# A change to a kernel

A Trainium2 kernel in Tile for eight cores. Each change is traced through the code before it is run; then its result is given, and at the end why.

## The inputs

From the reference program:

~~~python
kernel_name = 'mk_prb_d1_jaxref_r8_ab3586'
~~~

The reference program's inputs, by name, type and shape, before any split over the cores:

~~~text
L0_attn_input_seq_embs: bfloat16 [1, 2048, 256]
L0_attn_Wq: bfloat16 [256, 256]
L0_attn_Wk: bfloat16 [256, 256]
L0_attn_Wv: bfloat16 [256, 256]
L0_ffn_w_ln1: bfloat16 [256]
L0_ffn_wq: bfloat16 [256, 256]
L0_ffn_bq: bfloat16 [256]
L0_ffn_wk: bfloat16 [256, 256]
L0_ffn_bk: bfloat16 [256]
L0_ffn_wv: bfloat16 [256, 256]
L0_ffn_bv: bfloat16 [256]
L0_ffn_wo: bfloat16 [256, 256]
L0_ffn_w_ln2: bfloat16 [256]
L0_ffn_w_router: bfloat16 [256, 8]
L0_ffn_w_gate_e: bfloat16 [8, 256, 176]
L0_ffn_w_up_e: bfloat16 [8, 256, 176]
L0_ffn_w_down_e: bfloat16 [8, 176, 256]
L0_ffn_w_sh_gate: bfloat16 [256, 704]
L0_ffn_w_sh_up: bfloat16 [256, 704]
L0_ffn_w_sh_down: bfloat16 [704, 256]
L0_ffn_w_sh_eg: bfloat16 [256, 1]
~~~

## The kernel

This version passes the check below.

~~~python
import contextlib
import numpy as np
import ml_dtypes
import concourse.bass as bass
from concourse.kernels.custom_comms.mesh import tile_mesh_allgather_device
from concourse import mybir
F32 = mybir.dt.float32
BF = mybir.dt.bfloat16
FH = mybir.dt.float16
I32 = mybir.dt.int32
A = mybir.AluOpType
ACT = mybir.ActivationFunctionType
AX = mybir.AxisListType
RG = [list(range(8))]
EB = 82.0
def input_shard_spec():
    return {}
def _consts():
    inv = 1.0 / 1000000.0 ** (np.arange(0, 16, 2, dtype=np.float64) / 16)
    ang = np.arange(2048, dtype=np.float64)[:, None] * inv[None, :]
    ang = np.concatenate([ang, ang], 1)
    cos, sin = np.cos(ang), np.sin(ang)
    sgn = np.where(np.arange(16) < 8, -1.0, 1.0)[None, :]
    rt = np.concatenate([cos * 0.25, sin * sgn * 0.25, cos, sin * sgn], 1)
    mA = np.zeros((16, 16))
    for dp in range(16):
        for h in range(16):
            if h < 15 - dp:
                mA[dp, h] = -30000.0
    sel9 = np.zeros((9, 17 * 128))
    for c in range(2112):
        sel9[min(c // 176, 8), c] = 1
    ks = np.zeros((128, 132))
    ks[0, [0, 64]] = 1.0
    ks[1, [32, 96]] = 1.0
    ks[:, 128] = 1.002 / 2
    ks[:, 129] = 1.0
    ks[[0, 32, 64, 96], 129] = 0.0
    ks[0:2, 0:128] *= 1.006 / 4
    return dict(
        ks=np.concatenate([np.eye(128), ks], 1).astype(np.float32),
        rt=rt.astype(np.float16),
        ident=np.eye(128).astype(np.float16),
        mA=np.tile(mA.reshape(1, 256), (128, 1)).astype(np.float16),
        sel9=sel9.astype(np.float16),
    )
def kernel(tc, ins, outs):
    nc = tc.nc
    out = outs[0]
    I = {k.replace("L0_ffn_", "").replace("L0_attn_", "a_"): v[tuple([slice(None)] * len(v.shape))] for k, v in ins.items()}
    x = I["a_input_seq_embs"]
    C = {k: nc.inline_tensor(v, name="cst_" + k) for k, v in _consts().items()}
    V, S, G, T, SP = nc.vector, nc.scalar, nc.gpsimd, nc.tensor, nc.sync
    with contextlib.ExitStack() as st:
        st.enter_context(tc.block(schedule_with_timeline_sim=True))
        sb = st.enter_context(tc.sbuf_pool(name="sb", bufs=1))
        wk = st.enter_context(tc.sbuf_pool(name="wk", bufs=2))
        pp = st.enter_context(tc.sbuf_pool(name="pp", bufs=6))
        ps_s = st.enter_context(tc.psum_pool(name="ps_s", bufs=3))
        ps_a = st.enter_context(tc.psum_pool(name="ps_a", bufs=1))
        ps_m = st.enter_context(tc.psum_pool(name="ps_m", bufs=1))
        def t_(shape, dt, name, pool=sb, **k):
            return pool.tile(shape, dt, name=name, **k)
        def psm(dt=F32, n=512):
            return ps_m.tile([128, n], dt, name="m", tag="m")
        def pss(dt=F32, n=512):
            return ps_s.tile([128, 2, n], dt, name="s", tag="s")
        avb = ps_a.tile([128, 512], F32, name="avb")
        av = avb[:, 0:256]
        pid = SP.partition_id()
        xo = t_([128, 2, 256], BF, "xo")
        rt = t_([128, 2, 64], FH, "rt")
        xv = x[0].rearrange("(t n) c -> n t c", t=2)
        SP.dma_start(out=xo[:], in_=xv[bass.ds(pid * 128, 128)])
        rv = C["rt"][:, :].rearrange("(t n) c -> n t c", t=2)
        SP.dma_start(out=rt[:], in_=rv[bass.ds(pid * 128, 128)])
        wst = t_([128, 2, 768], BF, "wst")
        bia = t_([128, 512], BF, "bia")
        def ldw(i, n):
            S.dma_start(out=wst[:, :, 256 * i:256 * i + 256], in_=I[n].rearrange("(t p) c -> p t c", p=128))
        idt = t_([128, 128], FH, "idt")
        S.dma_start(out=idt[:], in_=C["ident"][:, :])
        identh = idt[:]
        wln1 = t_([128, 2], BF, "wln1")
        S.dma_start(out=wln1[:], in_=I["w_ln1"].rearrange("(t p) -> p t", p=128))
        ldw(0, "wq")
        ldw(1, "wk")
        ldw(2, "wv")
        mskA = t_([128, 256], FH, "mskA")
        maskA = mskA[:]
        kst = t_([128, 260], F32, "kst")
        identf, ksel, ksel1 = kst[:, 0:128], kst[0:2, 128:256], kst[:, 257:258]
        S.dma_start(out=kst[:], in_=C["ks"][:, :])
        for i, n in enumerate(["bq", "bk"]):
            SP.dma_start(out=bia[:, 256 * i:256 * i + 256], in_=I[n].unsqueeze(0).to_broadcast([128, 256]))
        SP.dma_start(out=mskA[:], in_=C["mA"][:, :])
        wA = t_([128, 3, 2, 256], BF, "wA")
        for i, n in enumerate(["a_Wq", "a_Wk", "a_Wv"]):
            SP.dma_start(out=wA[:, i, :, :], in_=I[n].rearrange("(t p) c -> p t c", p=128))
        wo = t_([128, 2, 256], BF, "wo")
        SP.dma_start(out=wo[:], in_=I["wo"].rearrange("(s p) c -> p s c", p=128))
        wln2 = t_([128, 2], BF, "wln2")
        SP.dma_start(out=wln2[:], in_=I["w_ln2"].rearrange("(t p) -> p t", p=128))
        wr = t_([128, 2, 9], BF, "wr")
        SP.dma_start(out=wr[:, :, 0:8], in_=I["w_router"].rearrange("(t p) e -> p t e", p=128))
        SP.dma_start(out=wr[:, :, 8:9], in_=I["w_sh_eg"].rearrange("(t p) e -> p t e", p=128))
        bvT = t_([128, 2], BF, "bvT")
        SP.dma_start(out=bvT[:], in_=I["bv"].rearrange("(t p) -> p t", p=128))
        sel9 = t_([9, 17 * 128], FH, "sel9")
        SP.dma_start(out=sel9[:], in_=C["sel9"][:, :])
        qa = [t_([128, 1024], FH, f"qa{t}") for t in range(2)]
        ka = [t_([128, 1024], FH, f"ka{t}") for t in range(2)]
        qf = [t_([128, 1024], FH, f"qf{t}") for t in range(2)]
        vext = [t_([128, 8, 64], BF, f"vext{t}") for t in range(2)]
        vsend = [t_([128, 8, 2, 32], BF, f"vsend{t}") for t in range(2)]
        qkp = [t_([128, 8, 2, 2, 32], FH, f"qkp{t}") for t in range(2)]
        eb = t_([128, 1], F32, "eb")
        for t in range(2):
            V.memset(qkp[t][:], 0.0)
            V.memset(qkp[t][:, :, 1, :, 0:1], -1.0)
            G.memset(vsend[t][:, :, :, 16:32], 0.0)
            G.memset(vsend[t][:, :, :, 16:17], 1.0)
        kbm = [t_([2, 16], F32, f"kbm{t}") for t in range(2)]
        kmat = [t_([128, 8], F32, f"kmat{t}") for t in range(2)]
        kpad = t_([128, 2, 272], FH, "kpad")
        vpad = t_([128, 2, 272], FH, "vpad")
        G.memset(kpad[:], 0.0)
        G.memset(vpad[:], 0.0)
        def rsqrt(y, v, shape, pool):
            V.tensor_scalar(y.bitcast(I32), v.bitcast(I32), -0.5, 1597463007.0, A.mult, A.add)
            a = pool.tile(shape, F32, name="rsa", tag="rsa")
            for _ in range(2):
                V.tensor_tensor(out=a[:], in0=v, in1=y, op=A.mult)
                V.scalar_tensor_tensor(out=a[:], in0=a[:], scalar=-0.5, in1=y, op0=A.mult, op1=A.mult)
                V.scalar_tensor_tensor(out=y, in0=a[:], scalar=1.5, in1=y, op0=A.add, op1=A.mult)
        pwr = t_([128, 1], F32, "pwr")
        G.memset(pwr[:], -0.5)
        s6 = t_([128, 2, 6], F32, "s6")
        mv = t_([128, 2, 2], F32, "mv")
        xc = t_([128, 2, 256], FH, "xc")
        vs = t_([128, 2, 2], F32, "vs")
        sd = t_([128, 2, 2], F32, "sd")
        rr = t_([128, 2, 2], F32, "rr")
        for t in range(2):
            V.bn_stats(s6[:, t, :], xo[:, t, :])
            V.bn_aggr(mv[:, t, :], s6[:, t, :])
            V.tensor_scalar(xc[:, t, :], xo[:, t, :], mv[:, t, 0:1], None, A.subtract)
            V.tensor_scalar(vs[:, t, 0:1], mv[:, t, 1:2], 1.0 + 1e-6, 1e-11, A.mult, A.add)
            V.tensor_scalar(vs[:, t, 1:2], mv[:, t, 1:2], 1e-5, None, A.add)
            S.activation(sd[:, t, :], vs[:, t, :], ACT.Sqrt)
            V.reciprocal(rr[:, t, :], sd[:, t, :])
        w1f = t_([128, 2], F32, "w1f")
        V.tensor_copy(w1f[:], wln1[:])
        w2f = t_([128, 2], F32, "w2f")
        G.tensor_copy(w2f[:], wln2[:])
        hT = t_([128, 2, 2, 128], FH, "hT")
        def project(t):
            pt = pss(FH, 1024)
            for kt in range(2):
                T.transpose(pt[:, kt, 0:128], xc[:, t, 128 * kt:128 * kt + 128], identh)
            for kt in range(2):
                V.tensor_scalar(hT[:, t, kt, :], pt[:, kt, 0:128], w1f[:, kt:kt + 1], None, A.mult)
            pj = pss()
            for x_ in (1, 0):
                for kt in range(2):
                    T.matmul(pj[:, x_, 0:256], lhsT=hT[:, t, kt, :], rhs=wst[:, kt, 256 * x_:256 * x_ + 256],
                             start=kt == 0, stop=kt == 1)
            pv = psm()
            for kt in range(2):
                T.matmul(pv[:, 0:256], lhsT=hT[:, t, kt, :], rhs=wst[:, kt, 512:768], start=kt == 0, stop=kt == 1)
            qk = wk.tile([128, 2, 16, 16], FH, name="qk")
            rtv = rt[:, t, :].rearrange("p (x s e) -> p x s e", x=2, s=2)
            t1 = wk.tile([128, 2, 16, 16], FH, name="t1")
            t2 = wk.tile([128, 2, 16, 16], FH, name="t2")
            sqs = wk.tile([128, 2, 16, 16], F32, name="sqs")
            n2 = wk.tile([128, 2, 16], F32, name="n2")
            for x_ in (1, 0):
                V.scalar_tensor_tensor(out=qk[:, x_].rearrange("p h d -> p (h d)"), in0=pj[:, x_, 0:256], scalar=rr[:, t, 0:1],
                                       in1=bia[:, 256 * x_:256 * x_ + 256], op0=A.mult, op1=A.add)
                S.activation(sqs[:, x_].rearrange("p h d -> p (h d)"), qk[:, x_].rearrange("p h d -> p (h d)"), ACT.Square)
                for hf in range(2):
                    (V, G)[x_].tensor_tensor(out=t2[:, x_, :, 8 * hf:8 * hf + 8], in0=qk[:, x_, :, 8 - 8 * hf:16 - 8 * hf],
                                             in1=rtv[:, x_, 1, 8 * hf:8 * hf + 8].unsqueeze(1).to_broadcast([128, 16, 8]),
                                             op=A.mult)
            V.tensor_tensor(out=t1[:], in0=qk[:], in1=rtv[:, :, 0, :].unsqueeze(2).to_broadcast([128, 2, 16, 16]), op=A.mult)
            kn = wk.tile([128, 16], F32, name="kn")
            qn = qkp[t][:, :, 0, :, 0]
            if t == 0:
                V.tensor_reduce(n2[:, 1, :], sqs[:, 1], axis=AX.X, op=A.add)
                S.activation(kn[:], n2[:, 1, :], ACT.Sqrt)
                V.tensor_reduce(n2[:, 0, :], sqs[:, 0], axis=AX.X, op=A.add)
                S.activation(qn, n2[:, 0, :].rearrange("p (s e) -> p s e", e=2), ACT.Sqrt)
            else:
                for x_ in (1, 0):
                    V.tensor_reduce(n2[:, x_, :], sqs[:, x_], axis=AX.X, op=A.add)
                ny = wk.tile([128, 2, 16], F32, name="ny")
                G.tensor_scalar(ny[:].bitcast(I32), n2[:].bitcast(I32), 0.5, 532487669.0, A.mult, A.add)
                nr = wk.tile([128, 2, 16], F32, name="nr")
                V.reciprocal(nr[:], ny[:])
                G.tensor_tensor(out=nr[:], in0=n2[:], in1=nr[:], op=A.mult)
                G.tensor_tensor(out=ny[:], in0=ny[:], in1=nr[:], op=A.add)
                G.tensor_scalar(kn[:], ny[:, 1, :], 0.5, None, A.mult)
                G.tensor_scalar(qn, ny[:, 0, :].rearrange("p (s e) -> p s e", e=2), 0.5, None, A.mult)
            S.activation(vsend[t][:, :, :, 0:16], pv[:, 0:256].rearrange("p (s h d) -> p s h d", s=8, h=2), ACT.Copy,
                         scale=rr[:, t, 0:1])
            if t == 0:
                warm = t_([128, 1], F32, "warm")
                S.activation(warm[:], n2[:, 0, 0:1], ACT.Exp, scale=0.0)
                V.tensor_scalar(eb[:], warm[:], EB, None, A.mult)
            for x_ in range(2):
                V.tensor_tensor(out=qkp[t][:, :, x_, :, 1:17],
                                in0=t1[:, x_].rearrange("p (s e) d -> p s e d", e=2),
                                in1=t2[:, x_].rearrange("p (s e) d -> p s e d", e=2), op=A.add)
            yield
            kT = pss()[:, 0, :]
            T.transpose(kT[0:16, 0:128], kn[:], identf)
            kmx = wk.tile([16, 1], F32, name="kmx")
            V.tensor_reduce(kmx[:], kT[0:16, 0:128], axis=AX.X, op=A.max)
            pq = psm(FH, 1024)
            for i in range(8):
                T.transpose(pq[:, 128 * i:128 * i + 128], qkp[t][:, i].rearrange("p x e d -> p (x e d)"), identh)
            qkT = t_([128, 8, 128], FH, f"qkT{t}")
            S.activation(qkT[:, 0:4, :].rearrange("p i n -> p (i n)"), pq[:, 0:512], ACT.Copy)
            V.tensor_copy(qkT[:, 4:8, :].rearrange("p i n -> p (i n)"), pq[:, 512:1024])
            with tc.collective(replica_groups=RG, shared_outs=[kbm[t][:, 0:8], qa[t][0:64, :], ka[t][0:64, :], vext[t][:]],
                               sems=3) as cc:
                s0, s1, s2 = cc.sems
                n0 = cc.remote_dma_broadcast_einops(kbm[t][:, 0:8].rearrange("e (r n) -> e r n", n=1), kmx[:], remote_sem=s0,
                                                    rearrange="R (S e) n -> S e R n")
                n = 0
                for x_ in range(2):
                    n += cc.remote_dma_broadcast_einops((qa, ka)[x_][t][0:64, :].rearrange("p (r n) -> p r n", r=8),
                                                        qkT[64 * x_:64 * x_ + 64], remote_sem=s1, rearrange="R p S n -> S p R n")
                n2_ = cc.remote_dma_broadcast_einops(vext[t][:], vsend[t][:].rearrange("p s h f -> p s (h f)"),
                                                     remote_sem=s2, rearrange="R p S f -> S p R f")
                cc.wait_inc(s0, n0, acquire=[kbm[t][:, 0:8]])
                cc.wait_inc(s1, n, acquire=[qa[t][0:64, :], ka[t][0:64, :]])
                cc.wait_inc(s2, n2_, acquire=[vext[t][:]])
            yield
        def shifts(t):
            V.tensor_tensor_scan(kbm[t][:, 8:16], kbm[t][:, 0:8], kbm[t][:, 0:8], kbm[0][:, 15:16] if t else 0.0, A.max, A.max)
            pk = pss()[:, 0, :]
            T.matmul(pk[:, 0:8], lhsT=ksel, rhs=kbm[t][:, 8:16], start=True, stop=True)
            S.activation(kmat[t][:], pk[:, 0:8], ACT.Identity, bias=ksel1)
        wg = t_([128, 2, 2112], BF, "wg")
        wu = t_([128, 2, 2112], BF, "wu")
        wd = t_([128, 17, 256], BF, "wd")
        def load_experts(part):
            def gate(*regions):
                if part:
                    for r_ in regions:
                        G.tensor_copy(r_, vext[part - 1][0:r_.shape[0], 0, 0:1])
            def routed(w, n, kt):
                gate(w[:, kt, 0:1])
                SP.dma_start(out=w[:, kt, 0:1408].rearrange("p (e i) -> p e i", e=8),
                             in_=I[n][:, 128 * kt:128 * kt + 128, :].rearrange("e p i -> p e i"))
            def shared(w, n):
                gate(w[:, 0, 1408:1409])
                SP.dma_start(out=w[:, :, 1408:2112], in_=I[n].rearrange("(t p) i -> p t i", p=128))
            if part == 0:
                routed(wg, "w_gate_e", 0)
                shared(wg, "w_sh_gate")
            elif part == 1:
                routed(wg, "w_gate_e", 1)
                shared(wu, "w_sh_up")
            else:
                routed(wu, "w_up_e", 0)
                routed(wu, "w_up_e", 1)
                gate(wd[:, 0, 0:1], wd[:, 11, 0:1], wd[0:64, 16, 0:1])
                SP.dma_start(out=wd[:, 0:11, :], in_=I["w_down_e"].rearrange("e i h -> (e i) h").rearrange("(t p) h -> p t h", p=128))
                SP.dma_start(out=wd[:, 11:16, :], in_=I["w_sh_down"][0:640, :].rearrange("(t p) h -> p t h", p=128))
                SP.dma_start(out=wd[0:64, 16, :], in_=I["w_sh_down"][640:704, :])
        load_experts(0)
        def prep(c):
            t, lc = c // 2, 512 * (c % 2)
            for b in range(4 * (c % 2), 4 * (c % 2) + 4):
                o, i_, k_ = qf[t][0:64, 128 * b:128 * b + 128], qa[t][0:64, 128 * b:128 * b + 128], kmat[t][0:64, b:b + 1]
                if c == 0 and b < 2:
                    S.activation(o, i_, ACT.Copy, scale=k_)
                else:
                    V.tensor_scalar(o, i_, k_, None, A.mult)
            if c:
                SP.dma_start(out=qf[t][64:128, lc:lc + 512], in_=qf[t][0:64, lc:lc + 512])
            if c % 2 == 0:
                SP.dma_start(out=ka[t][64:128, :], in_=ka[t][0:64, :])
        pcap = t_([128, 128], BF, "pcap")
        G.memset(pcap[:], 3.0e38)
        G.affine_select(out=pcap[:], in_=pcap[:], pattern=[[1, 128]], compare_op=A.is_ge, fill=0.0, base=0,
                        channel_multiplier=-1)
        csend = [t_([128, 8, 2, 32], F32, f"csend{t}") for t in range(2)]
        crecv = [t_([128, 16, 32], F32, f"crecv{t}") for t in range(2)]
        ptiles = {}
        last_p = [None]
        def scores(c, kb):
            t, lc = c // 2, 512 * (c % 2)
            w0 = max(0, kb - 4 * c) * 128
            s = pss()
            for h in range(2):
                g = 32 * (h + 2 * (kb % 2 if 4 * c + kb >= 8 else 0))
                T.matmul(s[:, h, w0:512], lhsT=ka[kb // 8][g:g + 32, 128 * (kb % 8):128 * (kb % 8) + 128],
                         rhs=qf[t][g:g + 32, lc + w0:lc + 512], start=True, stop=True, tile_position=(g, 0))
            return s
        def expo(c, kb, s):
            w0 = max(0, kb - 4 * c) * 128
            p = pp.tile([128, 2, 512], BF, name="p")
            S.activation(p[:, :, w0:512], s[:, :, w0:512], ACT.Exp, bias=eb[:])
            if kb >= 4 * c:
                V.tensor_tensor(out=p[:, :, w0:w0 + 128], in0=p[:, :, w0:w0 + 128],
                                in1=pcap[:].unsqueeze(1).to_broadcast([128, 2, 128]), op=A.min)
            ptiles[c, kb] = p
            last_p[0] = p
        def avm(c, kb):
            b0 = max(0, kb - 4 * c)
            p = ptiles.pop((c, kb))
            for h in range(2):
                for j in range(4):
                    T.matmul(av[32 * j:32 * j + 32, 128 * h + 32 * b0:128 * h + 128].rearrange("p (b i) -> p b i", i=32),
                             lhsT=vext[kb // 8][:, kb % 8, 32 * h:32 * h + 32],
                             rhs=p[:, h, :].rearrange("k (b j i) -> k j b i", j=4, i=32)[:, j, b0:, :],
                             start=kb == 0 and h == 0, stop=kb == 4 * c + 3 and h == 1, tile_position=(0, 32 * j))
            if kb == 4 * c + 3:
                for h in range(2):
                    V.transpose(csend[c // 2][:, 4 * (c % 2):4 * (c % 2) + 4, h, :],
                                av[:, 128 * h:128 * h + 128].rearrange("p (b e) -> p b e", e=32))
                if c % 2 == 1:
                    t = c // 2
                    with tc.collective(replica_groups=RG, shared_outs=[crecv[t][:]], sems=1) as cc:
                        (rs,) = cc.sems
                        n = cc.remote_dma_broadcast_einops(crecv[t][:].rearrange("p (r h) f -> p r (h f)", h=2),
                                                           csend[t][:].rearrange("p s h f -> p s (h f)"),
                                                           remote_sem=rs, rearrange="R p S f -> S p R f")
                        cc.wait_inc(rs, n, acquire=[crecv[t][:]])
        xn = t_([128, 2, 256], F32, "xn")
        xnb = t_([128, 2, 256], FH, "xnb")
        xnT = t_([128, 2, 2, 128], FH, "xnT")
        waT = t_([128, 2, 3, 256], BF, "waT")
        base = t_([128, 2, 256], F32, "base")
        bx = t_([128, 2, 256], F32, "bx")
        xnv = t_([128, 2, 256], F32, "xnv")
        bvr = t_([128, 2, 128], BF, "bvr")
        G.tensor_copy(bvr[:], bvT[:].unsqueeze(2).to_broadcast([128, 2, 128]))
        identb = t_([128, 128], BF, "identb")
        G.tensor_copy(identb[:], identh)
        def prepA():
            for t in range(2):
                V.tensor_scalar(xn[:, t, :], xo[:, t, :], mv[:, t, 0:1], rr[:, t, 1:2], A.subtract, A.mult)
                G.tensor_copy(xnb[:, t, :], xn[:, t, :])
                yield
            for i in range(3):
                pw = psm(BF, 1024)
                pwv = pw[:, 0:512].rearrange("p (k o) -> p k o", k=2)
                for it in range(2):
                    for ot in range(2):
                        T.transpose(pwv[:, it, 128 * ot:128 * ot + 128], wA[:, i, ot, 128 * it:128 * it + 128], identb)
                V.tensor_copy(waT[:, :, i, :].rearrange("p k (d h) -> p k h d", d=16),
                              pwv.rearrange("p k (h d) -> p k h d", h=16))
                yield
            px = psm(FH, 1024)
            pxv = px[:, 0:512].rearrange("p (t k n) -> p t k n", t=2, k=2)
            for t in range(2):
                for kt in range(2):
                    T.transpose(pxv[:, t, kt, :], xnb[:, t, 128 * kt:128 * kt + 128], identh)
            V.tensor_copy(xnT[:], pxv)
            yield
            pb = psm()
            for kt in range(2):
                T.matmul(pb[:, 0:256], lhsT=bvr[:, kt, :], rhs=wo[:, kt, :], start=kt == 0, stop=kt == 1)
            V.tensor_tensor(out=xnv[:], in0=pb[:, 0:256].unsqueeze(1).to_broadcast([128, 2, 256]), in1=xn[:], op=A.add)
            yield
        def win(tl, t, outer, inner, d0, nd):
            b = tl[:, t, :]
            return bass.AP(b.tensor, b.offset + 1 + d0 * outer, [b.ap[0], (outer, nd), (inner, 16), (1, 16)])
        def branchA(t, eng1, eng2):
            qA = wk.tile([128, 256], FH, name="qA")
            for i in range(3):
                if i == 0:
                    pa = psm()
                if i == 2:
                    pa = psm()
                o = pa[:, 256 * (i % 2):256 * (i % 2) + 256]
                for it in range(2):
                    T.matmul(o, lhsT=xnT[:, t, it, :], rhs=waT[:, it, i, :], start=it == 0, stop=it == 1)
                V.tensor_copy((qA[:], kpad[:, t, 16:272], vpad[:, t, 16:272])[i], o)
                yield
            prod = t_([128, 16, 16, 16], FH, "prod", wk)
            hp = t_([128, 8, 16, 16], FH, "hp", wk)
            def products(mk, eng):
                for d0 in range(0, 16, 2):
                    eng.tensor_tensor(out=prod[:, d0:d0 + 2], in0=mk(d0)[0], in1=mk(d0)[1], op=A.mult)
                    if d0 >= 8 and d0 % 4 == 2:
                        V.tensor_tensor(out=hp[:, d0 - 10:d0 - 6], in0=prod[:, d0 - 10:d0 - 6], in1=prod[:, d0 - 2:d0 + 2], op=A.add)
                    if d0 % 4 == 2:
                        yield
            qv = qA[:].rearrange("p (d h) -> p d h", d=16)
            yield from products(lambda d0: (qv[:, d0:d0 + 2].unsqueeze(2).to_broadcast([128, 2, 16, 16]),
                                            win(kpad, t, 16, 1, d0, 2)), eng1)
            hf = hp[:].rearrange("p d a b -> p d (a b)")
            V.tensor_tensor(out=hf[:, 0:4], in0=hf[:, 0:4], in1=hf[:, 4:8], op=A.add)
            V.tensor_tensor(out=hf[:, 0:2], in0=hf[:, 0:2], in1=hf[:, 2:4], op=A.add)
            yield
            sA = wk.tile([128, 256], F32, name="sA")
            V.tensor_tensor(out=sA[:], in0=hf[:, 0], in1=hf[:, 1], op=A.add)
            V.tensor_tensor(out=sA[:], in0=sA[:], in1=maskA, op=A.add)
            mA = wk.tile([128, 16], F32, name="mA")
            pSv = sA[:].rearrange("p (e h) -> p e h", e=16)
            V.tensor_reduce(mA[:], pSv.rearrange("p e h -> p h e"), axis=AX.X, op=A.max)
            dA = wk.tile([128, 16, 16], F32, name="dA")
            V.tensor_tensor(out=dA[:], in0=pSv, in1=mA[:].unsqueeze(1).to_broadcast([128, 16, 16]), op=A.subtract)
            pA = wk.tile([128, 16, 16], FH, name="pA")
            S.activation(pA[:], dA[:], ACT.Exp)
            yield
            lA = wk.tile([128, 16], F32, name="lA")
            V.tensor_reduce(lA[:], pA[:].rearrange("p e h -> p h e"), axis=AX.X, op=A.add)
            rA = wk.tile([128, 16], F32, name="rA")
            V.reciprocal(rA[:], lA[:])
            prod = t_([128, 16, 16, 16], FH, "prod", wk, tag="prod")
            hp = t_([128, 8, 16, 16], FH, "hp", wk, tag="hp")
            yield from products(lambda d0: (pA[:, d0:d0 + 2].unsqueeze(2).to_broadcast([128, 2, 16, 16]),
                                            win(vpad, t, 1, 16, d0, 2)), eng2)
            hf = hp[:].rearrange("p d a b -> p d (a b)")
            V.tensor_tensor(out=hf[:, 0:4], in0=hf[:, 0:4], in1=hf[:, 4:8], op=A.add)
            V.tensor_tensor(out=hf[:, 0:2], in0=hf[:, 0:2], in1=hf[:, 2:4], op=A.add)
            yield
            sO = wk.tile([128, 256], F32, name="sO")
            V.tensor_tensor(out=sO[:], in0=hf[:, 0], in1=hf[:, 1], op=A.add)
            oA = wk.tile([128, 256], F32, name="oA")
            V.tensor_tensor(out=oA[:].rearrange("p (h d) -> p h d", h=16), in0=sO[:].rearrange("p (d h) -> p h d", d=16),
                            in1=rA[:].unsqueeze(2).to_broadcast([128, 16, 16]), op=A.mult)
            G.tensor_tensor(out=bx[:, t, :], in0=oA[:], in1=xo[:, t, :], op=A.add)
            yield
        oall = [t_([128, 8, 256], BF, f"oall{t}") for t in range(2)]
        def tail(t, last):
            rl = wk.tile([128, 16], F32, name="rl")
            V.reciprocal(rl[:], crecv[t][:, :, 16])
            cn = wk.tile([128, 256], FH, name="cn")
            V.tensor_tensor(out=cn[:].rearrange("p (h d) -> p h d", h=16), in0=crecv[t][:, :, 0:16],
                            in1=rl[:].unsqueeze(2).to_broadcast([128, 16, 16]), op=A.mult)
            yield
            pt = psm(FH, 1024)
            for kt in range(2):
                T.transpose(pt[:, 128 * kt:128 * kt + 128], cn[:, 128 * kt:128 * kt + 128], identh)
            cT = wk.tile([128, 2, 128], FH, name="cT")
            V.tensor_copy(cT[:].rearrange("p k n -> p (k n)"), pt[:, 0:256])
            yield
            po = psm()
            for kt in range(2):
                T.matmul(po[:, 0:256], lhsT=cT[:, kt, :], rhs=wo[:, kt, :], start=kt == 0, stop=kt == 1)
            x2 = wk.tile([128, 256], F32, name="x2")
            V.tensor_tensor(out=x2[:], in0=po[:, 0:256], in1=xnv[:, t, :], op=A.add)
            yield
            sq = wk.tile([128, 256], F32, name="sq")
            ss = wk.tile([128, 1], F32, name="ss")
            S.activation(sq[:], x2[:], ACT.Square, accum_out=ss[:])
            V.tensor_scalar(ss[:], ss[:], 1.0 / 256, 1e-6, A.mult, A.add)
            r2 = wk.tile([128, 1], F32, name="r2")
            if last:
                G.tensor_tensor(out=r2[:], in0=ss[:], in1=pwr[:], op=A.pow)
            else:
                rsqrt(r2[:], ss[:], [128, 1], wk)
            h2 = wk.tile([128, 256], FH, name="h2")
            V.tensor_scalar(h2[:], x2[:], r2[:], None, A.mult)
            yield
            ph = psm(FH, 1024)
            for kt in range(2):
                T.transpose(ph[:, 128 * kt:128 * kt + 128], h2[:, 128 * kt:128 * kt + 128], identh)
            h2T = wk.tile([128, 2, 128], FH, name="h2T")
            for kt in range(2):
                V.tensor_scalar(h2T[:, kt, :], ph[:, 128 * kt:128 * kt + 128], w2f[:, kt:kt + 1], None, A.mult)
            yield
            pl = psm()
            for kt in range(2):
                T.matmul(pl[:, 0:9], lhsT=h2T[:, kt, :], rhs=wr[:, kt, :], start=kt == 0, stop=kt == 1)
            lg = wk.tile([128, 9], F32, name="lg")
            V.tensor_copy(lg[:], pl[:, 0:9])
            yield
            t8 = wk.tile([128, 8], F32, name="t8")
            V.max(t8[:], lg[:, 0:8])
            nl1 = wk.tile([128, 1], F32, name="nl1")
            V.tensor_scalar(nl1[:], t8[:, 0:1], -1.0, None, A.mult)
            ee = wk.tile([128, 8], F32, name="ee")
            es = wk.tile([128, 1], F32, name="es")
            th = wk.tile([128, 1], F32, name="th")
            S.activation(th[:], lg[:, 8:9], ACT.Tanh, scale=0.5)
            if last:
                V.tensor_scalar(nl1[:], nl1[:], 0.5, None, A.mult)
                tt = wk.tile([128, 8], F32, name="tt")
                S.activation(tt[:], lg[:, 0:8], ACT.Tanh, bias=nl1[:], scale=0.5)
                t2_ = wk.tile([128, 8], F32, name="t2_")
                V.tensor_scalar(t2_[:], tt[:], -1.0, 1.0, A.mult, A.add)
                V.reciprocal(t2_[:], t2_[:])
                V.scalar_tensor_tensor(out=ee[:], in0=tt[:], scalar=1.0, in1=t2_[:], op0=A.add, op1=A.mult)
                V.tensor_reduce(es[:], ee[:], axis=AX.X, op=A.add)
            else:
                S.activation(ee[:], lg[:, 0:8], ACT.Exp, bias=nl1[:], accum_out=es[:])
            V.reciprocal(es[:], es[:])
            cm9 = wk.tile([128, 9], F32, name="cm9")
            V.scalar_tensor_tensor(out=cm9[:, 0:8], in0=lg[:, 0:8], scalar=t8[:, 1:2], in1=ee[:], op0=A.is_ge, op1=A.mult)
            cmh = wk.tile([128, 9], FH, name="cmh")
            f = 1.0 if last else 0.5
            V.tensor_scalar(cmh[:, 0:8], cm9[:, 0:8], es[:], f, A.mult, A.mult)
            V.tensor_scalar(cmh[:, 8:9], th[:], 0.5 * f, 0.5 * f, A.mult, A.add)
            yield
            pc = psm(FH, 1024)
            T.transpose(pc[0:9, 0:128], cmh[:], identh)
            combT = wk.tile([9, 128], FH, name="combT")
            V.tensor_copy(combT[:], pc[0:9, 0:128])
            yield
            cbs = wk.tile([128, 17, 128], BF, name="cbs")
            act = wk.tile([128, 17, 128], BF, name="act")
            def cbs_group(i0):
                n = min(4, 17 - i0)
                m = 128 if i0 < 16 else 64
                pb = psm()
                for i in range(n):
                    T.matmul(pb[0:m, 128 * i:128 * i + 128], lhsT=sel9[:, 128 * (i0 + i):128 * (i0 + i) + m], rhs=combT[:],
                             start=True, stop=True)
                S.activation(cbs[0:m, i0:i0 + n, :].rearrange("p i n -> p (i n)"), pb[0:m, 0:128 * n], ACT.Copy)
            def gu_group(i0):
                n = min(4, 17 - i0)
                m = 128 if i0 < 16 else 64
                gu = pss()
                pg, pu = gu[:, 0, :], gu[:, 1, :]
                for p_, w in ((pg, wg), (pu, wu)):
                    for i in range(n):
                        for kt in range(2):
                            T.matmul(p_[0:m, 128 * i:128 * i + 128], lhsT=w[:, kt, 128 * (i0 + i):128 * (i0 + i) + m],
                                     rhs=h2T[:, kt, :], start=kt == 0, stop=kt == 1)
                nn = 128 * n
                tv = wk.tile([128, 512], BF, name="tv")
                if last:
                    tu = wk.tile([128, 512], BF, name="tu")
                    S.activation(tu[0:m, 0:nn], pg[0:m, 0:nn], ACT.Silu)
                else:
                    th2 = wk.tile([128, 512], BF, name="th2")
                    S.activation(th2[0:m, 0:nn], pg[0:m, 0:nn], ACT.Tanh, scale=0.5)
                    tu = wk.tile([128, 512], BF, name="tu")
                    V.scalar_tensor_tensor(out=tu[0:m, 0:nn], in0=th2[0:m, 0:nn], scalar=1.0, in1=pg[0:m, 0:nn], op0=A.add, op1=A.mult)
                V.tensor_tensor(out=tv[0:m, 0:nn], in0=tu[0:m, 0:nn], in1=pu[0:m, 0:nn], op=A.mult)
                return tv, nn, m, n
            def act_group(i0, tv, nn, m, n):
                V.tensor_tensor(out=act[0:m, i0:i0 + n, :].rearrange("p i n -> p (i n)"), in0=tv[0:m, 0:nn],
                                in1=cbs[0:m, i0:i0 + n, :].rearrange("p i n -> p (i n)"), op=A.mult)
            py = avb[:, 256:512] if last else None
            def down(i0):
                for it in range(i0, min(i0 + 4, 17)):
                    m = 128 if it < 16 else 64
                    T.matmul(py, lhsT=act[0:m, it, :], rhs=wd[0:m, it, :], start=it == 0, stop=it == 16)
            for i0 in range(0, 17, 4):
                if last:
                    r_ = gu_group(i0)
                    cbs_group(i0)
                else:
                    cbs_group(i0)
                    r_ = gu_group(i0)
                act_group(i0, *r_)
                if last and i0:
                    down(i0 - 4)
                yield
            if last:
                down(16)
            else:
                py = psm()[:, 0:256]
                for i0 in range(0, 17, 4):
                    down(i0)
            G.tensor_tensor(out=base[:, t, :], in0=bx[:, t, :], in1=x2[:], op=A.add)
            og = wk.tile([128, 256], BF, name="og")
            V.tensor_tensor(out=og[:], in0=py, in1=base[:, t, :], op=A.add)
            yield
            tile_mesh_allgather_device(tc, oall[t][:], og[:], "R p f -> S p R f", replica_groups=RG, stream="out")
            SP.dma_start(out=out[0, 1024 * t:1024 * t + 1024, :].rearrange("(r p) f -> p r f", p=128), in_=oall[t][:])
            yield
        dm0 = t_([128, 1], F32, "dm0")
        G.memset(dm0[:], 0.0)
        units = [(c, kb) for c in range(4) for kb in range(4 * c + 4)]
        import itertools
        fill1 = itertools.chain(prepA(), branchA(0, G, G), branchA(1, G, V))
        fill2 = tail(0, False)
        def pump(g, n):
            for _ in range(n):
                if next(g, 0) == 0:
                    break
        p0, p1 = project(0), project(1)
        next(p0)
        next(p0)
        next(p1)
        shifts(0)
        prep(0)
        prev = []
        for u in range(0, len(units), 2):
            pair = units[u:u + 2]
            c, kb = pair[0]
            ss = [scores(*k) for k in pair]
            for k, s in zip(pair, ss):
                expo(*k, s)
            for k in prev:
                avm(*k)
            prev = pair
            if (c, kb) == (0, 0):
                load_experts(1)
                prep(1)
                next(p1)
                pump(fill1, 9)
            if (c, kb) == (0, 2):
                shifts(1)
                prep(2)
                prep(3)
                load_experts(2)
            if c < 2:
                pump(fill1, 2)
            else:
                pump(fill1, 1)
                pump(fill2, 1 if c == 3 else 2 if kb >= 4 else 0)
        for k in prev:
            avm(*k)
        pump(fill1, 100)
        pump(fill2, 100)
        dm = t_([128, 1], F32, "dm")
        S.activation(dm[:], last_p[0][:, 0, 384:385], ACT.Silu)
        for _ in tail(1, True):
            pass
~~~

## The check

Each version is built for the chip and then run in the instruction-level simulator with its race detector on. The run must end, and the outputs must be finite and agree with the reference within bounds. A version can fail by a data race, a semaphore race, a deadlock, NaN or inf, wrong values, a read of memory that it has not written, or a refusal by the build. The simulator fills memory that was never written with NaN and refuses most reads of bytes that still belong to an earlier tile. Tile gives a tile its slot at its first write; tiles of one tag take their slots in the order in which the code first writes them, while other ready work may be reordered; a deadlock over slots is found when the kernel is built.

## Change 1, to the kernel above

~~~diff
--- before.py
+++ after.py
@@ -41,6 +41,7 @@
         ks=np.concatenate([np.eye(128), ks], 1).astype(np.float32),
         rt=rt.astype(np.float16),
         ident=np.eye(128).astype(np.float16),
+        identb=np.eye(128).astype(ml_dtypes.bfloat16),
         mA=np.tile(mA.reshape(1, 256), (128, 1)).astype(np.float16),
         sel9=sel9.astype(np.float16),
     )
@@ -93,10 +94,12 @@
         S.dma_start(out=kst[:], in_=C["ks"][:, :])
         for i, n in enumerate(["bq", "bk"]):
             SP.dma_start(out=bia[:, 256 * i:256 * i + 256], in_=I[n].unsqueeze(0).to_broadcast([128, 256]))
-        SP.dma_start(out=mskA[:], in_=C["mA"][:, :])
+        identb = t_([128, 128], BF, "identb")
+        SP.dma_start(out=identb[:], in_=C["identb"][:, :])
         wA = t_([128, 3, 2, 256], BF, "wA")
         for i, n in enumerate(["a_Wq", "a_Wk", "a_Wv"]):
             SP.dma_start(out=wA[:, i, :, :], in_=I[n].rearrange("(t p) c -> p t c", p=128))
+        SP.dma_start(out=mskA[:], in_=C["mA"][:, :])
         wo = t_([128, 2, 256], BF, "wo")
         SP.dma_start(out=wo[:], in_=I["wo"].rearrange("(s p) c -> p s c", p=128))
         wln2 = t_([128, 2], BF, "wln2")
@@ -339,22 +342,20 @@
         xnv = t_([128, 2, 256], F32, "xnv")
         bvr = t_([128, 2, 128], BF, "bvr")
         G.tensor_copy(bvr[:], bvT[:].unsqueeze(2).to_broadcast([128, 2, 128]))
-        identb = t_([128, 128], BF, "identb")
-        G.tensor_copy(identb[:], identh)
+        qA = [t_([128, 256], FH, f"qA{t}") for t in range(2)]
         def prepA():
             for t in range(2):
                 V.tensor_scalar(xn[:, t, :], xo[:, t, :], mv[:, t, 0:1], rr[:, t, 1:2], A.subtract, A.mult)
                 G.tensor_copy(xnb[:, t, :], xn[:, t, :])
-                yield
+            yield
+            pw = pss(BF, 1024)
             for i in range(3):
-                pw = psm(BF, 1024)
-                pwv = pw[:, 0:512].rearrange("p (k o) -> p k o", k=2)
+                pwv = pw[:, i // 2, 512 * (i % 2):512 * (i % 2) + 512].rearrange("p (k o) -> p k o", k=2)
                 for it in range(2):
                     for ot in range(2):
                         T.transpose(pwv[:, it, 128 * ot:128 * ot + 128], wA[:, i, ot, 128 * it:128 * it + 128], identb)
-                V.tensor_copy(waT[:, :, i, :].rearrange("p k (d h) -> p k h d", d=16),
-                              pwv.rearrange("p k (h d) -> p k h d", h=16))
-                yield
+                S.activation(waT[:, :, i, :].rearrange("p k (d h) -> p k h d", d=16),
+                             pwv.rearrange("p k (h d) -> p k h d", h=16), ACT.Copy)
             px = psm(FH, 1024)
             pxv = px[:, 0:512].rearrange("p (t k n) -> p t k n", t=2, k=2)
             for t in range(2):
@@ -362,26 +363,31 @@
                     T.transpose(pxv[:, t, kt, :], xnb[:, t, 128 * kt:128 * kt + 128], identh)
             V.tensor_copy(xnT[:], pxv)
             yield
+            pa = pss()
+            for i in range(3):
+                o = pa[:, i // 2, 256 * (i % 2):256 * (i % 2) + 256]
+                for it in range(2):
+                    T.matmul(o, lhsT=xnT[:, 0, it, :], rhs=waT[:, it, i, :], start=it == 0, stop=it == 1)
+                S.activation((qA[0][:], kpad[:, 0, 16:272], vpad[:, 0, 16:272])[i], o, ACT.Copy)
+            yield
+        def prepB():
             pb = psm()
             for kt in range(2):
                 T.matmul(pb[:, 0:256], lhsT=bvr[:, kt, :], rhs=wo[:, kt, :], start=kt == 0, stop=kt == 1)
             V.tensor_tensor(out=xnv[:], in0=pb[:, 0:256].unsqueeze(1).to_broadcast([128, 2, 256]), in1=xn[:], op=A.add)
             yield
+            for i in range(3):
+                if i != 1:
+                    pa = psm()
+                o = pa[:, 256 * (i % 2):256 * (i % 2) + 256]
+                for it in range(2):
+                    T.matmul(o, lhsT=xnT[:, 1, it, :], rhs=waT[:, it, i, :], start=it == 0, stop=it == 1)
+                V.tensor_copy((qA[1][:], kpad[:, 1, 16:272], vpad[:, 1, 16:272])[i], o)
+                yield
         def win(tl, t, outer, inner, d0, nd):
             b = tl[:, t, :]
             return bass.AP(b.tensor, b.offset + 1 + d0 * outer, [b.ap[0], (outer, nd), (inner, 16), (1, 16)])
         def branchA(t, eng1, eng2):
-            qA = wk.tile([128, 256], FH, name="qA")
-            for i in range(3):
-                if i == 0:
-                    pa = psm()
-                if i == 2:
-                    pa = psm()
-                o = pa[:, 256 * (i % 2):256 * (i % 2) + 256]
-                for it in range(2):
-                    T.matmul(o, lhsT=xnT[:, t, it, :], rhs=waT[:, it, i, :], start=it == 0, stop=it == 1)
-                V.tensor_copy((qA[:], kpad[:, t, 16:272], vpad[:, t, 16:272])[i], o)
-                yield
             prod = t_([128, 16, 16, 16], FH, "prod", wk)
             hp = t_([128, 8, 16, 16], FH, "hp", wk)
             def products(mk, eng):
@@ -391,7 +397,7 @@
                         V.tensor_tensor(out=hp[:, d0 - 10:d0 - 6], in0=prod[:, d0 - 10:d0 - 6], in1=prod[:, d0 - 2:d0 + 2], op=A.add)
                     if d0 % 4 == 2:
                         yield
-            qv = qA[:].rearrange("p (d h) -> p d h", d=16)
+            qv = qA[t][:].rearrange("p (d h) -> p d h", d=16)
             yield from products(lambda d0: (qv[:, d0:d0 + 2].unsqueeze(2).to_broadcast([128, 2, 16, 16]),
                                             win(kpad, t, 16, 1, d0, 2)), eng1)
             hf = hp[:].rearrange("p d a b -> p d (a b)")
@@ -573,7 +579,8 @@
         G.memset(dm0[:], 0.0)
         units = [(c, kb) for c in range(4) for kb in range(4 * c + 4)]
         import itertools
-        fill1 = itertools.chain(prepA(), branchA(0, G, G), branchA(1, G, V))
+        pA_ = prepA()
+        fill1 = itertools.chain(branchA(0, G, G), prepB(), branchA(1, G, G))
         fill2 = tail(0, False)
         def pump(g, n):
             for _ in range(n):
@@ -582,9 +589,12 @@
         p0, p1 = project(0), project(1)
         next(p0)
         next(p0)
+        next(pA_)
         next(p1)
+        next(pA_)
         shifts(0)
         prep(0)
+        next(pA_)
         prev = []
         for u in range(0, len(units), 2):
             pair = units[u:u + 2]
@@ -599,22 +609,22 @@
                 load_experts(1)
                 prep(1)
                 next(p1)
-                pump(fill1, 9)
             if (c, kb) == (0, 2):
                 shifts(1)
                 prep(2)
                 prep(3)
                 load_experts(2)
-            if c < 2:
-                pump(fill1, 2)
-            else:
-                pump(fill1, 1)
-                pump(fill2, 1 if c == 3 else 2 if kb >= 4 else 0)
+            pump(fill1, 1)
+            if c == 2 and kb >= 2:
+                pump(fill2, 2 if kb >= 6 else 1)
         for k in prev:
             avm(*k)
         pump(fill1, 100)
-        pump(fill2, 100)
         dm = t_([128, 1], F32, "dm")
         S.activation(dm[:], last_p[0][:, 0, 384:385], ACT.Silu)
-        for _ in tail(1, True):
-            pass
+        fill3 = tail(1, True)
+        for i in range(8):
+            pump(fill3, 1)
+            pump(fill2, 1)
+        pump(fill2, 100)
+        pump(fill3, 100)
~~~

### Trace

1. The hunks in order.
 - `_consts` gains `identb`, a 128×128 bfloat16 identity.
 - The SP queue loads it into an `identb` tile, and the `mskA` load moves behind the three `wA` loads.
 - The `G.tensor_copy(identb[:], identh)` goes; `qA` becomes two `sb` tiles, `qA0` and `qA1`.
 - `prepA` loses one yield, puts all three weight transposes in one `pss(BF, 1024)` tile, evacuates on ScalarE, and gains the t=0 projections in a `pss()` tile.
 - The new `prepB` holds the `pb`/`xnv` step and the t=1 projections. `branchA` loses its projections.
 - `fill1` becomes `branchA(0, G, G)`, `prepB()`, `branchA(1, G, G)`. `prepA` is driven by three `next(pA_)` calls.
 - The pump schedule in the main loop changes, and the two tails are interleaved at the end.

2. `identb`: is it legal, and is it written before use? `ml_dtypes` is imported, source and destination are both bfloat16, so the SP DMA does not cast. The Trainium skill's DMA page ties only casts to GpSimd. The load stands well before the first transpose in `prepA`. Closed.

3. `mskA` is read only in `branchA` through `maskA`. Its load is still traced long before, so its later place on SP costs only time.

4. `pw = pss(BF, 1024)` is 2×1024×2 = 4096 bytes, two banks, the same as every other "s" tile. Three slots make 6 banks, plus one each for `ps_a` and `ps_m`: 8. Trip i=0 uses bank 0 elements 0:512, i=1 bank 0 elements 512:1024, i=2 bank 1 elements 0:512. ScalarE reads bank 0 for i=0 while TensorE wants it for i=1; both go through one tile, and Tile orders same-bank accesses of two engines within a tensor.

5. The operands of `S.activation(waT..., pwv..., ACT.Copy)` are [128, 2, 16, 16] on both sides, with three free dims. ScalarE may read PSUM at bfloat16 and writes SBUF here. The `vsend` activation already has a three-free-dim form. Legal.

6. `pa = pss()` in `prepA`: i=0 and i=1 sit in bank 0 columns 0:256 and 256:512, i=2 in bank 1. Each group runs `it` 0 then 1 before the next starts, so a later `start` clears bits only of a finished group; its data stay.

7. Does `next(pA_)` ever run out? `prepA` now yields after `xn`/`xnb`, after `xnT`, and after `pa`: three yields, three calls. Its inputs `mv` and `rr` are computed for both t before. The "s" order is p0's `pt`, `pj`, `kT`, then p1's `pt`, `pj`, then `pw`, `pk`, `pa`, then scores. Each is read by instructions traced before the slot returns to use, and none of these waits on a later "s" tile.

8. The readers of `qA[0]`, `kpad[:, 0]`, `vpad[:, 0]` are in `branchA(0)`, first pumped in the loop after the third `next(pA_)`. The t=1 parts are written in `prepB`, ahead of `branchA(1)` in the chain. Those names are in order.

9. `xnv` moved too. Its only writer is now the first segment of `prepB`: `V.tensor_tensor(out=xnv[:], in0=pb...`. Its reader is the third segment of `tail`: `V.tensor_tensor(out=x2[:], in0=po[:, 0:256], in1=xnv[:, t, :], op=A.add)`. Does the writer still come first? The pumps must be counted.

10. Yields of `branchA`: the first `products` yields at d0 = 2, 6, 10, 14, which is 4; one after the `hf` adds; one after `pA`; 4 in the second `products`; one after its `hf` adds; one after `bx`. Total 12. So pumps 1 to 12 of `fill1` stay in `branchA(0)`, and pump 13 is the first to enter `prepB`.

11. The loop has 40 units, 20 pairs, and `pump(fill1, 1)` once per pair. c=0 takes pumps 1–2, c=1 pumps 3–6, c=2 pumps 7–12 (kb = 0, 2, 4, 6, 8, 10), c=3 pumps 13–20. Therefore `xnv` is written at (3, 0).

12. `fill2` runs under `if c == 2 and kb >= 2`, with `2 if kb >= 6 else 1`.
 - (2, 2): segment 1, `rl` and `cn`. `crecv[0]` was received by the collective in `avm(1, 7)`, traced as `prev` in pair (2, 0), so that read is in order.
 - (2, 4): segment 2, `pt` and `cT`.
 - (2, 6): segments 3 and 4. Segment 3 traces the `x2` add with `in1=xnv[:, 0, :]`.
 - (2, 8) and (2, 10): segments 5 to 8.

13. At (2, 6) only 10 pumps of `fill1` have run, so the code is inside `branchA(0)`'s second products and `prepB` has not started. The read of `xnv` is traced three pairs before its only write. Could scheduling rescue it? Tile derives dependencies from the order in which the code traces accesses; a later write is ordered after this read, not before it. No memset or other line writes `xnv`. In the old code `prepA` was at the head of `fill1`, with `pump(fill1, 9)` on the first pair, so `xnv` was written there.

14. What would the read return? `xnv` has one slot in `sb`, given only at a first write that has not happened. The access touches bytes never written under that tile. NaN values would follow from `x2` on, but the read itself is met first.

15. The remaining places. `base` reads `bx[:, 0, :]`, written at pump 12, and `tail(0)`'s `base` is traced after the loop: ordered. `tail(1, True)` begins after `pump(fill1, 100)`, so `xnv` and `bx[:, 1, :]` exist. The interleaved tails keep at most two tiles of each "wk" tag live, and each `psm()` tile is used up within its segment. The change of `branchA(1)` to GpSimd products touches only SBUF.

16. Ranking: the early read of `xnv` follows from generator order alone, on every schedule, and precedes any NaN in an output. The forecast is a read of memory never written, by the `x2` add of `tail(0)`. A complaint by the builder over the slotless tile would be the same fault reported earlier.

Verdict before the run: it reads memory that it has not written, or goes out of bounds (chance of passing: 3 in 100).

### Result

The version read memory that it had not written, or went out of bounds.

~~~text
concourse.bass_interp.WorkerFailure: Worker process crashed during simulation: 1 (exit code 1), 2 (exit code 1), 3 (exit code 1), 4 (exit code 1), 5 (exit code 1), 6 (exit code 1), 7 (exit code 1), 8 (exit code 1)
Worker 1 raised RuntimeError: Attempt to read data for sbuf tensor xnv_226 (id: 64) accessed memory that's uninitialized
(The other workers' errors are in this exception's `raised`, and on stderr.)
~~~

## Trying a fix

Steps 9 to 14 found this fault: the message names sbuf tensor `xnv_226` as uninitialized. The read comes at (2, 6), the write only at (3, 0). A repair must trace the write before the third segment of `tail(0)`; `prepA`, where it stood before, finishes ahead of the loop.

~~~diff
--- before.py
+++ after.py
@@ -370,6 +370,4 @@
                     T.matmul(o, lhsT=xnT[:, 0, it, :], rhs=waT[:, it, i, :], start=it == 0, stop=it == 1)
                 S.activation((qA[0][:], kpad[:, 0, 16:272], vpad[:, 0, 16:272])[i], o, ACT.Copy)
-            yield
-        def prepB():
             pb = psm()
             for kt in range(2):
@@ -377,4 +375,5 @@
             V.tensor_tensor(out=xnv[:], in0=pb[:, 0:256].unsqueeze(1).to_broadcast([128, 2, 256]), in1=xn[:], op=A.add)
             yield
+        def prepB():
             for i in range(3):
                 if i != 1:
~~~

The third `next(pA_)` now traces the only write of `xnv` before any pump of `fill2`. `bvr`, `wo` and `xn` are written earlier. The one "m" slot passes from `px` to `pb` to the `pq` of `project(1)`, each read within its own segment. `prepA` keeps three yields, and `prepB` drops to three, so `branchA(0)` still ends at pump 12. No tile is added. The remaining risk is a fault in the interleaved tails, which the crash would have hidden. Chance of passing: 90 in 100.

The patched version passed the check.

The run confirms that with `xnv` written in `prepA` the read at (2, 6) is sound, and that no second fault was behind it in the simulator; the patched version was not run on a chip. This cures the fault. It gives up the place of the `pb` matmuls inside the loop: they now stand ahead of the first `scores`. Chaining `prepB()` before `branchA(0, G, G)` would also trace the write first, at pump 1; that form was not run. The forecast's "so `branchA(0)` still ends at pump 12" draws on the wrong count: `prepB` stands behind `branchA(0)`, so its length has no bearing.

## Why change 1 failed

Tile takes dependencies from the order in which the code traces accesses, so a read traced before its only write has no producer to wait for. Before the change the order was safe because `prepA` headed `fill1` and had 7 segments, and `pump(fill1, 9)` on the first pair ran them all.

The trace in hindsight. The forecast was right. Steps 9 to 13 decided it, and their counts hold when recounted.

Step 1's "`prepA` loses one yield" holds only for the printed `yield` lines, four before and three after. The yields executed, which the pumps count, went from seven (2+3+1+1) to three. Step 2 is wrong that the DMA page ties only casts to GpSimd: it ties accumulating DMAs there too. The `identb` load does neither, so the step's conclusion stands.

The result settles step 16's doubt about a builder complaint: the error came during simulation, so the build did not stop on the tile. The patched version passed, which bears out that the other hunks, as they stand together, hid no further fault that the check finds.

To carry over. When work is moved between generators that a main loop pumps by hand, count the segments ahead of each moved write and the pumps given per pair, and check that its first reader, in whatever generator or plain code it stands, is traced later.
